# A change to a kernel

A Trainium2 kernel in raw Bass. Each change is traced through the code before it is run; then its result is given, and at the end why.

## The inputs

The reference program's inputs, by name, type and shape:

~~~text
L0_attn_a_x: float32 [1, 2048, 128]
L0_attn_a_Wq: float32 [128, 128]
L0_attn_a_Wk: float32 [128, 128]
L0_attn_a_Wv: float32 [128, 128]
L0_attn_b_Wq: float32 [128, 128]
L0_attn_b_bq: float32 [128]
L0_attn_b_Wk: float32 [128, 128]
L0_attn_b_bk: float32 [128]
L0_attn_b_Wv: float32 [128, 128]
L0_attn_b_bv: float32 [128]
L0_attn_b_Wp: float32 [128, 128]
L0_attn_b_bp: float32 [128]
L0_ffn_Wr: float32 [128, 8]
L0_ffn_br: float32 [8]
L0_ffn_W1: float32 [8, 128, 512]
L0_ffn_b1: float32 [8, 512]
L0_ffn_W2: float32 [8, 512, 128]
L0_ffn_b2: float32 [8, 128]
L1_attn_a_in_proj_w: float32 [512, 128]
L1_attn_a_conv_w: float32 [256, 1, 4]
L1_attn_a_conv_b: float32 [256]
L1_attn_a_x_proj_w: float32 [64, 256]
L1_attn_a_dt_proj_w: float32 [256, 64]
L1_attn_a_dt_proj_b: float32 [256]
L1_attn_a_A_log: float32 [256]
L1_attn_a_D: float32 [256]
L1_attn_a_out_proj_w: float32 [128, 256]
L1_attn_b_W_DQ: float32 [128, 32]
L1_attn_b_b_DQ: float32 [32]
L1_attn_b_W_UQ: float32 [32, 1024]
L1_attn_b_b_UQ: float32 [1024]
L1_attn_b_W_DKV: float32 [128, 32]
L1_attn_b_b_DKV: float32 [32]
L1_attn_b_W_UK: float32 [32, 1024]
L1_attn_b_b_UK: float32 [1024]
L1_attn_b_W_UV: float32 [32, 1024]
L1_attn_b_b_UV: float32 [1024]
L1_attn_b_W_QR: float32 [32, 256]
L1_attn_b_b_QR: float32 [256]
L1_attn_b_W_KR: float32 [128, 32]
L1_attn_b_b_KR: float32 [32]
L1_attn_b_W_O: float32 [1024, 128]
L1_attn_b_b_O: float32 [128]
L1_ffn_kernel: float32 [128, 128]
L1_ffn_bias: float32 [128]
L1_ffn_a: float32 [128, 16]
L1_ffn_b: float32 [16, 128]
L2_attn_a_W_in: float32 [128, 512]
L2_attn_a_conv_w: float32 [256, 1, 3]
L2_attn_a_conv_b: float32 [256]
L2_attn_a_W_B: float32 [256, 16]
L2_attn_a_W_C: float32 [256, 16]
L2_attn_a_A: float32 [16]
L2_attn_a_D: float32 [256]
L2_attn_a_W_out: float32 [256, 128]
L2_attn_b_wq: float32 [16, 128, 8]
L2_attn_b_bq: float32 [16, 1, 8]
L2_attn_b_wk: float32 [16, 128, 8]
L2_attn_b_bk: float32 [16, 1, 8]
L2_attn_b_wv: float32 [16, 128, 8]
L2_attn_b_bv: float32 [16, 1, 8]
L2_attn_b_wo: float32 [128, 128]
L2_attn_b_bo: float32 [128]
L2_ffn_wi: float32 [512, 128]
L2_ffn_bi: float32 [512]
L2_ffn_wo: float32 [128, 512]
L2_ffn_bo: float32 [128]
L2_ffn_lora_A: float32 [8, 16, 128]
L2_ffn_lora_B: float32 [8, 512, 16]
L2_ffn_gate_w: float32 [8, 128]
L2_ffn_gate_b: float32 [8]
L3_attn_a_Wq: float32 [128, 128]
L3_attn_a_Wk: float32 [128, 128]
L3_attn_a_Wv: float32 [128, 128]
L3_attn_a_Wkl: float32 [128, 128]
L3_attn_a_Wvl: float32 [128, 128]
L3_attn_a_haar_Wk: float32 [4, 8, 8]
L3_attn_a_haar_Wv: float32 [4, 8, 8]
L3_attn_a_haar_scale: float32 [4]
L3_attn_a_Wg: float32 [128, 256]
L3_attn_a_bg: float32 [128]
L3_attn_a_Wgo: float32 [1, 128]
L3_attn_a_bgo: float32 [1]
L3_attn_a_Wo: float32 [128, 128]
L3_attn_a_bo: float32 [128]
L3_attn_b_w_qkv: float32 [128, 384]
L3_attn_b_w_out: float32 [128, 128]
L3_attn_b_b_out: float32 [128]
L3_attn_b_mask_logits: float32 [5]
L3_ffn_gate_w: float32 [128, 8]
L3_ffn_gate_b: float32 [8]
L3_ffn_w1: float32 [8, 128, 512]
L3_ffn_b1: float32 [8, 512]
L3_ffn_w2: float32 [8, 512, 128]
L3_ffn_b2: float32 [8, 128]
~~~

## The kernel

This version passes the check below. Parts that the changes do not touch are left out, as marked.

~~~python
from contextlib import ExitStack
import numpy as np
import concourse.bass as bass
from concourse import mybir
F32 = mybir.dt.float32
BF16 = mybir.dt.bfloat16
ACT = mybir.ActivationFunctionType
ALU = mybir.AluOpType
AX = mybir.AxisListType
P = 128
T = 2048
D = 128
# ... lines 13 to 22 left out
class Chain:
    def __init__(self, eng, sem, base=0, at=0):
        self.eng, self.sem, self.base, self.n = eng, sem, base, at
    def link(self, ins):
        ins.then_inc(self.sem, 1)
        self.n += 1
        self.eng.wait_ge(self.sem, self.n + self.base)
# ... lines 30 to 46 left out
def residual_and_norm(g, pairs=None, bias=None, first=False, jobs=(), jobs_ready=None, tables_in=None, key_rows=None, router=None):
# ... lines 48 to 50 left out
    with Stage(g, "norm") as st:
# ... lines 52 to 92 left out
        with nc.Block() as block:
            @block.tensor
            def _(pe):
# ... lines 96 to 109 left out
                def project_chunk(c):
                    wait_for_chunk(c)
                    for n, (at, job, _who, _k) in enumerate(steps):
# ... lines 113 to 122 left out
                        for j, (lhsT, rhs) in enumerate(job.pairs):
# ... lines 124 to 128 left out
                for n, (ps, c, half) in enumerate(pieces if not first else ()):
                    if c >= 3:
                        pe.wait_ge(x_ready, n - 1)
                    for k, i in enumerate(range(TPC) if half is None else range(2 * half, 2 * half + 2)):
                        if pairs is None:
                            ins = pe.transpose(ps[:, tile(k)], yT[:, tile(c * TPC + i)], ident[:])
                        for j, (x, w) in enumerate(pairs or ()):
# ... lines 136 to 159 left out
            def _(dve):
# ... lines 161 to 201 left out
                if not last:
# ... lines 203 to 207 left out
                    for n, (c, _job, who, _k) in enumerate(steps):
# ... lines 209 to 212 left out
                    for n, (c, _job, who, _k) in enumerate(steps):
# ... lines 214 to 225 left out
            def _(act):
# ... lines 227 to 230 left out
                def normalize(c):
# ... lines 232 to 234 left out
                    for k, i in enumerate(others(c)):
# ... lines 236 to 239 left out
                    for k, i in enumerate(others(c)):
# ... lines 241 to 245 left out
                if not last:
# ... lines 247 to 257 left out
                    for n, (c, _job, who, _k) in enumerate(steps):
# ... lines 259 to 263 left out
                    for n, (c, _job, who, _k) in enumerate(steps):
# ... lines 265 to 275 left out
def project(g, name, jobs, weights):
    nc = g.nc
    NB = 8
    with Stage(g, name) as st:
# ... lines 280 to 287 left out
        with nc.Block() as block:
            @block.tensor
            def _(pe):
                pe.wait_ge(weights, 16)
                for n, (c, job, _w, _k) in enumerate(steps):
# ... lines 293 to 296 left out
                    for j, (lhsT, rhs) in enumerate(job.pairs):
# ... lines 298 to 301 left out
            def _(act):
                act.wait_ge(weights, 16)
                for n, (c, job, who, _k) in enumerate(steps):
# ... lines 305 to 310 left out
            def _(dve):
                dve.wait_ge(weights, 16)
                for n, (c, job, who, _k) in enumerate(steps):
# ... lines 314 to 355 left out
def route(g, mode):
    nc, W, v = g.nc, g.W, g.logits
    rows = {"gates": 24, "mask": 8, "pair": 19}[mode]
    with Stage(g, "route") as st:
# ... lines 360 to 370 left out
        with nc.Block() as block:
            @block.tensor
            def _(pe):
                pe.wait_ge(picks_ready, 1)
                for c in range(NC):
# ... lines 376 to 379 left out
                    for i in range(TPC):
                        ins = pe.transpose(turned[c % 2][:, tile(i)], packed[:, c * TPC + i, :], g.ident_bf[:])
# ... lines 382 to 439 left out
def experts(g, weights, name, b2, selector):
# ... lines 441 to 443 left out
    STEPS = NC * NF
    TURN = 2 * STEPS
    SLOTS, LAG = 4, 2
    with Stage(g, "experts") as st:
# ... lines 448 to 456 left out
        with nc.Block() as block:
            @block.sync
            def _(sp):
                for p in range(2):
                    sp.dma_start(wbuf[p][:], dram[p * P:(p + 1) * P, :]).then_inc(w_in[p], 16)
                with sp.Fori(1, E_N // 2) as k:
                    for p in range(2):
                        sp.wait_ge(w2_done, k * TURN - TURN + STEPS * (p + 1))
                        sp.dma_start(wbuf[p][:], dram[bass.ds(k * (2 * P) + p * P, P), :]).then_inc(w_in[p], 16)
            @block.tensor
            def _(pe):
# ... lines 468 to 470 left out
                with pe.Fori(0, E_N // 2) as k:
                    for n in range(TURN + LAG):
                        if n < TURN:
# ... lines 474 to 477 left out
                            if f == 0:
                                if n >= 2 * NF:
                                    pe.wait_ge(hg_ready, k * TURN + (n - NF))
                                pe.matmul(gps[n // NF % 2][:], selector[:, bass.ds(k * (2 * P) + p * P, P)],
                                          g.gateT[:, chunk(c)], start=True, stop=True)
                            if n >= 2:
                                pe.wait_ge(hr_ready, k * TURN + (n - 1))
                            pe.matmul(hps[n % 2][:], w[:, f * P:(f + 1) * P], nT[:, chunk(c)],
                                      start=True, stop=True).then_inc(h_ready, 1)
                        if n >= LAG:
                            m = n - LAG
                            p, c, f = m // STEPS, m // NF % NC, m % NF
                            pe.wait_ge(hg_ready, k * TURN + (m + 1))
# ... lines 491 to 496 left out
            def _(act):
                with act.Fori(0, E_N // 2) as k:
                    for n in range(TURN):
                        p, f = n // STEPS, n % NF
                        act.wait_ge(h_ready, k * TURN + (n + 1))
                        if n >= SLOTS:
                            act.wait_ge(hg_ready, k * TURN + (n - SLOTS + 1))
# ... lines 504 to 512 left out
            def _(dve):
                with dve.Fori(0, E_N // 2) as k:
                    for n in range(TURN):
                        dve.wait_ge(hr_ready, k * TURN + (n + 1))
                        if n >= SLOTS:
                            dve.wait_ge(w2_done, k * TURN + (n - SLOTS + 1))
# ... lines 519 to 533 left out
HEADS, DH = 16, 8
# ... lines 535 to 543 left out
def exp_steps(causal):
    if causal:
# ... lines 546 to 551 left out
    for tiles in which:
        group = []
        for j, c, place in tiles:
            group.append((n, j, c, P * (j % TPC) if causal and c == j // TPC else 0, place))
# ... lines 556 to 558 left out
def max_units(causal):
    if not causal:
# ... lines 561 to 571 left out
class HeadRows:
    def __init__(self, st, sets, fill_at, fill, doubled):
        self.fill_at, self.fill, self.doubled = fill_at, fill, doubled
        self.qs = [st.sb(f"qs{i}", [P, T], BF16) for i in range(sets)]
        self.ks = [st.sb(f"ks{i}", [P, T], BF16) for i in range(sets)]
        self.q = [st.sb(f"q{i}", [P, T], BF16) for i in range(3)]
        self.k = [st.sb(f"k{i}", [P, T], BF16) for i in range(3)]
        self.twice = [st.sb(f"twice{i}", [P, T], BF16) for i in range(2 if doubled else 0)]
        self.rows_in = [st.sem(f"rows_in{i}") for i in range(sets)]
        self.stored, self.filled = st.sem("stored"), st.sem("filled")
        self.FILLED = 16 * sets
        self.STORED = 16 * (8 if doubled else 6)
        six = ((0, 0, 0, 1, 1, 2), (0, 1, 2, 0, 1, 0))
        self.places = six if doubled else [[(i // 3, i % 3)[x] for i in range(PAIRS)] for x in range(2)]
    def fill_keys(self, eng):
        for k in self.ks:
            eng.dma_start(k[self.fill_at:self.fill_at + 3, :].rearrange("p (n k) -> p n k", k=FILL),
                          self.fill.unsqueeze(1).to_broadcast([3, T // FILL, FILL])).then_inc(self.filled, 16)
    def copy_queries(self, eng, a):
        for i, b in enumerate(self.places[0]):
            if a == b:
                eng.dma_start(self.qs[0][DH * i:DH * (i + 1), :], self.q[a][0:DH, :]).then_inc(self.rows_in[0], 16)
    def copy_keys(self, eng, a):
# ... lines 595 to 605 stand in the diff
    whole = {"q": qT, "k": kT}
    HALF = T // 2
    with Stage(g, "prepare") as st:
        vps = [st.ps(f"vps{i}", [P, CW]) for i in range(NC)]
        rest = {s: st.sb(f"rest_{s}", [P, T]) for s in "qk"}
        part = {s: [[st.sem(f"{s}_part{a}_half{i}") for i in range(2)] for a in range(3)] for s in "qk"}
        less = {s: [[st.sem(f"{s}_less{a}_half{i}") for i in range(2)] for a in range(2)] for s in "qk"}
        v_ready, v_done, two_done = (st.sem(n) for n in ("v_ready", "v_done", "two_done"))
        def half(x, i):
            return x[:, i * HALF:(i + 1) * HALF]
        def wait_for_part(eng, s, a):
            eng.wait_ge(part[s][a][0], 1)
            eng.wait_ge(part[s][a][1], 1)
        with nc.Block() as block:
            @block.tensor
            def _(pe):
                pe.wait_ge(weights, 16)
                for c in range(NC if bv is not None else 0):
                    pe.matmul(vps[c][:].rearrange("p (t d) -> p t d", d=D), g.W["ones_row"], bv[0:1, :].unsqueeze(1).to_broadcast([1, TPC, D]),
                              start=True, stop=False, skip_group_check=True)
                for i in range(NT):
                    ins = pe.matmul(vps[i // TPC][:, tile(i % TPC)], nT[:, tile(i)], Wv, start=bv is None, stop=True, skip_group_check=True)
                ins.then_inc(v_ready, 1)
            @block.vector
            def _(dve):
# ... lines 631 to 633 left out
                    for s in "qk":
                        dve.wait_ge(part[s][0][i], 1)
                        dve.tensor_tensor(half(rest[s], i), half(whole[s], i), half(parts[s][0], i), ALU.subtract).then_inc(less[s][0][i], 1)
                for i in range(2):
                    for s in "qk":
                        dve.wait_ge(part[s][1][i], 1)
                        dve.tensor_tensor(half(rest[s], i), half(rest[s], i), half(parts[s][1], i), ALU.subtract).then_inc(less[s][1][i], 1)
                dve.memset(Vt[:, :, :, DH:ROW], 1.0)
                for n, t in enumerate(twice):
                    wait_for_part(dve, "q", n + 1)
                    dve.tensor_scalar(t[:], parts["q"][n + 1][:], 2.0, None, ALU.mult).then_inc(two_done, 1)
            @block.scalar
            def _(act):
                for s in "qk":
                    act.activation(half(parts[s][0], 1), half(whole[s], 1), ACT.Identity).then_inc(part[s][0][1], 1)
                for a in (1, 2):
                    for i in range(2):
                        for s in "qk":
                            act.wait_ge(less[s][a - 1][i], 1)
                            act.activation(half(parts[s][a], i), half(rest[s], i), ACT.Identity).then_inc(part[s][a][i], 1)
                act.wait_ge(v_ready, 1)
# ... lines 655 to 667 stand in the diff
                    wait_for_part(sp, "q", a)
                    rows.copy_queries(sp, a)
                    wait_for_part(sp, "k", a)
                    rows.copy_keys(sp, a)
def load_queries(g, eng, h, a, q_rows, arrived, halves=(0, 1)):
    part = g.scratch["q_parts"][a:a + 1, h * DH:(h + 1) * DH, :]
    n, at = 3 - a, (0, 3, 5)[a] * DH
    for low in (HIGH * x for x in halves):
        eng.dma_start(q_rows[low + at:low + at + n * DH, :], part.to_broadcast([n, DH, T])).then_inc(arrived, 16)
def load_keys(g, eng, h, a, k_rows, arrived, halves=(0, 1)):
    n, at = 3 - a, (0, 3, 5)[a] * DH
    for low in (HIGH * x for x in halves):
        eng.dma_start(k_rows[low + at:low + at + n * DH, :], g.scratch["k_parts"][0:n, h * DH:(h + 1) * DH, :]).then_inc(arrived, 16)
def load_small(g, sp, h, q_rows, k_rows, arrived):
    q_dram, k_dram = g.scratch["q_parts"], g.scratch["k_parts"]
    rows = slice(h * DH, (h + 1) * DH)
    sp.dma_start(q_rows[SIX:HIGH, :], q_dram[4:5, rows, :].to_broadcast([2, DH, T])).then_inc(arrived, 16)
    sp.dma_start(k_rows[SIX:HIGH, :], k_dram[1:3, rows, :]).then_inc(arrived, 16)
    sp.dma_start(q_rows[HIGH + SIX:TWICE, :], q_dram[3, rows, :]).then_inc(arrived, 16)
    sp.dma_start(k_rows[HIGH + SIX:TWICE, :], k_dram[2, rows, :]).then_inc(arrived, 16)
SIX_IN = 16 * 12
M_IN = 16 * 5
SIX_COPIED = 16 * 12
def head_loop(g, Vt, attnT, rows, causal):
    nc = g.nc
    groups, S = exp_steps(causal)
    NG = len(groups)
    SECOND = [0] + [j for group in groups for _n, j, _c, _off, place in group if place == 4]
    SECOND_AT = 2 * DH
    units = max_units(causal)
# ... lines 698 to 707 stand in the diff
    def rows_there(h):
        return (SIX_COPIED if h % SETS == 0 else SIX_IN) + SIX_IN * (h // SETS)
    def m_there(h):
        return M_IN + (SIX_IN // 2 if h % SETS == 0 else 0) + M_IN * (h // SETS)
    with Stage(g, "heads") as st:
        sps = [st.ps(f"sps{i}", [P, CW]) for i in range(SB)]
        mps = [st.ps(f"mps{i}", [P, 2 * CW]) for i in range(2)]
        ops = st.ps("ops", [P, CW])
        pslot = [st.sb(f"p{i}", [P, CW]) for i in range(PS)]
        osb = [st.sb(f"osb{i}", [P, CW]) for i in range(2)]
        z = st.sb("z", [P, T // A])
        z2 = st.sb("z2", [P, T // A])
        more = g.yT[:, 0:T // 2]
        Vz = st.sb("Vz", [P, len(SECOND) * HEADS + 1 if causal else 1, SECOND_AT + ROW])
        v_flat = Vz[:].rearrange("p n r -> p (n r)")
        spread = st.sb("spread", [P, A, P])
        mx = [st.sb(f"mx{i}", [P, NT, 2]) for i in range(2)]
        m, mrest = st.sb("m", [P, NT]), st.sb("mrest", [P, NT])
        mparts = st.sb("mparts", [P, 3, NT], BF16)
        mT = [st.sb(f"mT{i}", [3 * NT, P], BF16) for i in range(2)]
        m_in = [st.sem(f"m_in{i}") for i in range(SETS)]
        o_out = [st.sem(f"o_out{i}") for i in range(2)]
        v_cleared, v_placed, z_joined = (st.sem(n) for n in ("v_cleared", "v_placed", "z_joined"))
        (dve_cleared, sc_ready, ex_done, pv_done, mx_ready, mx_taken, m_joined, m_split, o_copied, spread_in,
         inverted, spread_done, joined) = (st.sem(n) for n in (
             "dve_cleared", "sc_ready", "ex_done", "pv_done", "mx_ready", "mx_taken", "m_joined", "m_split",
             "o_copied", "spread_in", "inverted", "spread_done", "joined"))
        STORED = (2 * NC + (4 if causal else 0)) * 16
        def entry(h, n):
            return 1 + h * (S + 1) + n + (1 if n > TURN and h + 1 < HEADS else 0)
# ... lines 738 to 747 stand in the diff
                if causal:
                    pool.memset(Vz[:], 0.0).then_inc(v_cleared, 1)
                    pool.wait_ge(v_cleared, 1)
                    for i, j in enumerate(SECOND):
                        pool.tensor_copy(Vz[:, i * HEADS:(i + 1) * HEADS, SECOND_AT:], Vt[:, j]).then_inc(v_placed, 1)
                ch = Chain(pool, m_split)
                for h in range(HEADS):
                    pool.wait_ge(m_joined, h + 1)
                    if h:
                        pool.wait_ge(sc_ready, turned(h - 1) + 1)
                    split3(ch, pool, [mparts[:, a, :] for a in range(3)], m[:], mrest[:])
            @block.sync
            def _(sp):
                def store(sp, h):
                    if causal and h == 0:
                        sp.wait_ge(dve_cleared, 4)
                    sp.wait_ge(o_copied, h + 1)
                    for c in range(NC):
                        at = 32 * c
                        sp.dma_start(attnT[h * DH:(h + 1) * DH, chunk(c)], osb[h % 2][at:at + DH, :]).then_inc(o_out[h % 2], 16)
                        sp.dma_start(z[h * A + 2 * c:h * A + 2 * c + 2, :], osb[h % 2][at + DH:at + ROW, :]).then_inc(o_out[h % 2], 16)
                    for place, c in enumerate((3, 2) if causal else ()):
                        at = 32 * place + SECOND_AT
                        sp.dma_start(more[h * DH:(h + 1) * DH, chunk(c - 2)], osb[h % 2][at:at + DH, :]).then_inc(o_out[h % 2], 16)
                        sp.dma_start(z2[h * A + 2 * c:h * A + 2 * c + 2, :], osb[h % 2][at + DH:at + ROW, :]).then_inc(o_out[h % 2], 16)
                def put_maxima(sp, h):
                    sp.wait_ge(ex_done, turned(h) + 1)
                    sp.dma_start(qs[h % SETS][TWICE:SUM_ROWS, :], mT[h % 2][:]).then_inc(m_in[h % SETS], 16)
                def load_rows(sp, h):
                    for a in range(3):
                        load_queries(g, sp, h, a, qs[h % SETS], rows_in[h % SETS])
                        load_keys(g, sp, h, a, ks[h % SETS], rows_in[h % SETS])
                def load_products(sp, h):
# ... lines 781 to 791 stand in the diff
                    if h + 2 < HEADS:
                        if h:
                            sp.wait_ge(sc_ready, entry(h - 1, S - 1) + 1)
                        load_rows(sp, h + 2)
                        load_products(sp, h + 2)
                    if h:
                        store(sp, h - 1)
                    if h + 1 < HEADS:
                        put_maxima(sp, h + 1)
                store(sp, HEADS - 1)
                sp.wait_ge(spread_in, 16)
                for i in range(2):
                    sp.wait_ge(o_out[i], STORED * HEADS // 2)
            @block.tensor
            def _(pe):
                def max_pass(xs):
                    for x in xs:
                        h, u = divmod(x, U)
                        i, half, w, diag = units[u]
                        if u == 0:
                            pe.wait_ge(rows_in[h % SETS], rows_there(h))
                        if x >= 2:
                            pe.wait_ge(mx_taken, x - 1)
                        for b in range(0, w, CW):
                            n = min(CW, w - b)
                            low = HIGH if b and h else 0
# ... lines 818 to 828 stand in the diff
                    if e >= SB:
                        pe.wait_ge(ex_done, e - SB + 1)
                    pe.transpose(sps[e % SB][:, 0:P // 2].bitcast(BF16)[0:3 * NT, :], mparts[:].rearrange("p a t -> p (a t)"),
                                 g.ident_bf[:]).then_inc(sc_ready, 1)
                def scores(h, n, j, c, off, _place):
                    e = entry(h, n)
                    if n == 0:
                        pe.wait_ge(m_in[h % SETS], m_there(h))
                    if e >= SB:
                        pe.wait_ge(ex_done, e - SB + 1)
                    diag = causal and c == j // TPC
                    ins = pe.matmul(sps[e % SB][:, 0:CW - off], ks[h % SETS][0:SUM_ROWS, tile(j)],
                                    qs[h % SETS][0:SUM_ROWS, c * CW + off:(c + 1) * CW], start=True, stop=not diag)
                    if diag:
                        ins = pe.matmul(sps[e % SB][:, 0:P], g.ident_bf[:], g.mask_k[:], start=False, stop=True)
                    ins.then_inc(sc_ready, 1)
                def product(h, s):
                    pe.wait_ge(ex_done, entry(h, groups[s][-1][0]) + 1)
                    if s == 0:
                        if h:
                            pe.wait_ge(o_copied, h)
                        else:
                            pe.wait_ge(dve_cleared, 1)
                            if causal:
                                pe.wait_ge(v_placed, len(SECOND))
                    for n, j, c, off, place in groups[s]:
                        row = 32 * (c if place < NC else place - NC)
                        p = pslot[(h * S + n) % PS][:, 0:CW - off]
                        if causal and (s == 0 or place >= NC):
                            at = (SECOND.index(j) * HEADS + h) * (SECOND_AT + ROW) + (SECOND_AT if s == 0 else 0)
                            ins = pe.matmul(ops[row:row + SECOND_AT + ROW, off:CW], v_flat[:, at:at + SECOND_AT + ROW], p, start=(s == 0),
                                            stop=True, tile_position=(0, row), skip_group_check=True)
                        else:
                            ins = pe.matmul(ops[row:row + ROW, off:CW], Vt[:, j, h, :], p, start=(s == 0), stop=(causal or s == NG - 1),
# ... lines 863 to 873 stand in the diff
                for h in range(HEADS):
                    for s, group in enumerate(groups):
                        for tile_of in group:
                            n = tile_of[0]
                            scores(h, *tile_of)
                            while x < due(h, n):
                                both = causal and x % 2 == 0
                                max_pass([x, x + 1] if both else [x])
                                x += 2 if both else 1
                            if n == TURN and h + 1 < HEADS:
                                turn_max(h + 1)
                            while late and late[0][0] <= h * S + n - LATE:
                                product(*late.pop(0)[1])
                        late.append((h * S + group[-1][0], (h, s)))
                for _n, which in late:
                    product(*which)
                pe.wait_ge(inverted, 1)
                pe.wait_ge(spread_in, 16)
                pe.wait_ge(mx_taken, HEADS * U)
                for a in range(A):
                    at = (a % 4) * (CW // 2)
                    pe.matmul(mps[a // 4][:, at:at + CW // 2], spread[:, a, :], z[:], start=True, stop=True).then_inc(spread_done, 1)
            @block.scalar
            def _(act):
                def copy_max(h):
                    e = turned(h)
                    act.wait_ge(sc_ready, e + 1)
                    if h >= 2:
                        act.wait_ge(m_in[(h - 2) % SETS], m_there(h - 2))
                    act.activation(mT[h % 2][:], sps[e % SB][:, 0:P // 2].bitcast(BF16)[0:3 * NT, :], ACT.Identity).then_inc(ex_done, 1)
                def copy_out(h):
                    act.wait_ge(pv_done, NG * (h + 1))
# ... lines 906 to 911 stand in the diff
                for h in range(HEADS):
                    for group in groups:
                        for n, _j, _c, off, _place in group:
                            e, x = entry(h, n), h * S + n
                            act.wait_ge(sc_ready, e + 1)
                            if x >= PS:
                                old_h, old_n = divmod(x - PS, S)
                                act.wait_ge(pv_done, old_h * NG + group_of(old_n) + 1)
                            act.activation(pslot[x % PS][:, 0:CW - off], sps[e % SB][:, 0:CW - off], ACT.Exp,
                                           scale=SCALE / 2).then_inc(ex_done, 1)
                            if n == TURN and h + 1 < HEADS:
                                copy_max(h + 1)
                            if n == OUT and h:
                                copy_out(h - 1)
                copy_out(HEADS - 1)
            @block.vector
            def _(dve):
                def join_max(h):
                    dve.wait_ge(mx_taken, U * (h + 1))
                    if h:
                        dve.wait_ge(m_split, 5 * h)
                    dve.tensor_reduce(m[:], mx[h % 2][:], AX.X, ALU.max).then_inc(m_joined, 1)
                dve.memset(ops[:], 0.0).then_inc(dve_cleared, 1)
                for i in range(2):
                    dve.memset(mx[i][:], -3e38).then_inc(dve_cleared, 1)
                dve.wait_ge(dve_cleared, 3)
                if causal:
                    dve.memset(z2[:], 0.0).then_inc(dve_cleared, 1)
                for x in range(HEADS * U):
                    h, u = divmod(x, U)
# ... lines 942 to 950 stand in the diff
                    dve.wait_ge(o_out[i], STORED * HEADS // 2)
                if causal:
                    dve.tensor_tensor(z[:], z[:], z2[:], ALU.add).then_inc(z_joined, 1)
                    dve.wait_ge(z_joined, 1)
                dve.reciprocal(z[:], z[:]).then_inc(inverted, 1)
                if causal:
                    dve.tensor_tensor(attnT[:, T // 2:], attnT[:, T // 2:], more, ALU.add).then_inc(z_joined, 1)
                    dve.wait_ge(z_joined, 2)
                for c in range(NC):
                    dve.wait_ge(spread_done, 2 * c + 2)
                    dve.tensor_tensor(attnT[:, chunk(c)], attnT[:, chunk(c)], mps[c // 2][:, (c % 2) * CW:(c % 2 + 1) * CW],
                                      ALU.mult).then_inc(joined, 1)
def plain_attention(g):
    W, ready = g.W, g.loaded["L2b"]
    with ExitStack() as mem:
        Vt = mem.enter_context(g.nc.sbuf_tensor("L2b_v", [P, NT, HEADS, ROW], F32))
        rows = HeadRows(mem.enter_context(Stage(g, "head_rows")), SETS, TWICE, g.minus[0:3, :], True)
        with ExitStack() as inner:
            qT = inner.enter_context(g.nc.sbuf_tensor("L2b_qT", [P, T], F32))
            kT = inner.enter_context(g.nc.sbuf_tensor("L2b_kT", [P, T], F32))
            residual_and_norm(g, *g.pending, jobs=[Job(qT, [(W["L2b_wq"], g.nT)], W["L2b_bq"]),
# ... lines 972 to 975 left out
        head_loop(g, Vt, attnT, rows, causal=False)
        residual_and_norm(g, [(attnT, W["L2b_wo"])], W["L2b_bo"], router=(W["L2f_gw"], W["L2f_gb"], g.loaded["L2f"]))
def rotary_attention(g):
    nc, W, ready = g.nc, g.W, g.loaded["L0b"]
    with ExitStack() as mem:
        Vt = mem.enter_context(nc.sbuf_tensor("L0b_v", [P, NT, HEADS, ROW], F32))
        rows = HeadRows(mem.enter_context(Stage(g, "head_rows")), SETS, TWICE, g.minus[0:3, :], True)
# ... lines 983 to 1010 left out
        head_loop(g, Vt, attnT, rows, causal=True)
        residual_and_norm(g, [(attnT, W["L0b_Wp"])], W["L0b_bp"], router=(W["L0f_Wr"], W["L0f_br"], g.loaded["L0f"]))
N_FREQ = DH // 2 + 1
def filtered_attention(g):
    nc, W, ready = g.nc, g.W, g.loaded["L3b"]
    with ExitStack() as mem:
        Vt = mem.enter_context(nc.sbuf_tensor("L3b_v", [P, NT, HEADS, ROW], F32))
        rows = HeadRows(mem.enter_context(Stage(g, "head_rows")), SETS, TWICE, g.minus[0:3, :], True)
# ... lines 1019 to 1047 left out
        head_loop(g, Vt, attnT, rows, causal=False)
# ... lines 1049 to 1125 left out
def softplus(g, x, spare):
    nc = g.nc
    with Stage(g, "softplus") as st:
        abs_ready, tail_ready, done = st.sem("abs_ready"), st.sem("tail_ready"), st.sem("done")
        n = x[0].shape[1]
        with nc.Block() as block:
            @block.vector
            def _(dve):
                for i, (a, s) in enumerate(zip(x, spare)):
# ... lines 1135 to 1137 left out
                for i, (a, s) in enumerate(zip(x, spare)):
# ... lines 1139 to 1141 left out
            def _(act):
                for i, (a, s) in enumerate(zip(x, spare)):
# ... lines 1144 to 1147 left out
def clipped_scan(g, e, u_both, states):
    nc = g.nc
    with Stage(g, "clipped") as st:
# ... lines 1151 to 1161 left out
        with nc.Block() as block:
            @block.scalar
            def _(act):
# ... lines 1165 to 1168 left out
                for i in range(2):
                    for kind, out in enumerate((low, high)):
                        act.activation(out[:, i], bound[:, kind, i].rearrange("p t b -> p b t"), ACT.Identity).then_inc(bound_there, 1)
            @block.vector
            def _(dve):
# ... lines 1174 to 1198 left out
                while d < NBLK:
# ... lines 1200 to 1484 left out
def latent_attention(g):
    nc, W, ready, nT = g.nc, g.W, g.loaded["L1b"], g.nT
    with Stage(g, "mla_mem") as mem:
# ... lines 1488 to 1544 left out
        with Stage(g, "mla_join") as st:
# ... lines 1546 to 1548 left out
            z_in, pc_in, inverted, stored, spread, done = (st.sem(n) for n in ("z_in", "pc_in", "inverted", "stored", "spread", "done"))
            A, size = W["L2a_A"], st.sb("size", [N_STATE, 1])
            sized, on_act, soft = st.sem("sized"), st.sem("on_act"), st.sem("soft")
            zd, zrd = g.scratch["z"][0:MLA_H, :], g.scratch["zr"][0:MLA_H, :]
            with nc.Block() as block:
                @block.sync
                def _(sp):
                    sp.dma_start(z[:], zd.rearrange("h (a b) -> (h a) b", b=NZ)).then_inc(z_in, 16)
                    for i in range(2):
                        sp.dma_start(pc[i][:], g.scratch["pc"][i * P:(i + 1) * P, :]).then_inc(pc_in, 16)
                    sp.wait_ge(inverted, 1)
                    sp.dma_start(zrd.rearrange("h (a b) -> (h a) b", b=NZ), z[:]).then_inc(stored, 16)
                    sp.wait_ge(stored, 16)
# ... lines 1562 to 1593 left out
def latent_head_loop(g, cq, keys, mrow, minus, Vt, L):
    nc = g.nc
    S = NT * 2
    U = NT * 2
    RING = 3
    SLOTS = 6
    SUMS = 4
    FIRST, LAST = SUMS + 2, 24
    TURNED = 28
    with Stage(g, "latent_heads") as st:
# ... lines 1604 to 1616 left out
        (L_ready, q_ready, q_copied, sc_ready, ex_done, pv_done, added_even, added_odd, z_done, mx_ready, mx_taken, m_split,
         m_turned, m_copied, o_copied, z_copied, o_out, dve_done, dve_cleared) = (st.sem(n) for n in (
             "L_ready", "q_ready", "q_copied", "sc_ready", "ex_done", "pv_done", "added_even", "added_odd", "z_done",
             "mx_ready", "mx_taken", "m_split", "m_turned", "m_copied", "o_copied", "z_copied", "o_out", "dve_done", "dve_cleared"))
        pc_dram, z_dram = g.scratch["pc"], g.scratch["z"]
        ADDS = S // 2 - 1
        MAPS = 32
        def due(p):
            return max(0, min(U, -(-(p - FIRST + 1) * U // (LAST - FIRST + 1))))
        def slot(p, h):
            return pslot[(S * h + p) % SLOTS]
        def taken(eng, p, h):
            eng.wait_ge(added_odd if p % 2 else added_even, ADDS * h + max(1, p // 2))
        def query_bank(h, c):
            return ops if h == 0 and c % 2 else misc
        def score_number(p, h):
            return U + h * (S + U) + p + (due(p - 1) if h + 1 < MLA_H else 0)
        def max_number(u, h):
            step = next(p for p in range(S) if u < due(p))
            return u if h == 0 else U + (h - 1) * (S + U) + step + 1 + u
        def bank(number, x):
            return ring[2 * (number % RING) + x]
        freed = {score_number(p, h): (ex_done, 2 * (S * h + p + 1)) for h in range(MLA_H) for p in range(S)}
        freed.update({max_number(u, h): (mx_taken, 2 * (U * h + u + 1)) for h in range(MLA_H) for u in range(U)})
        assert sorted(freed) == list(range(MLA_H * (S + U)))
        with nc.Block() as block:
            @block.sync
            def _(sp):
                def store(sp, h):
                    sp.wait_ge(o_copied, h + 1)
                    for c in range(NC):
                        q = DC * c
                        sp.dma_start(pc_dram[h * DC:(h + 1) * DC, chunk(c)], osb[0][q:q + DC, :]).then_inc(o_out, 16)
                    sp.wait_ge(z_copied, h + 1)
                    for c in range(NC):
                        q = DC * c
                        sp.dma_start(z_dram[h:h + 1, chunk(c)], osb[1][q:q + 1, :]).then_inc(o_out, 16)
                for h in range(MLA_H):
# ... lines 1655 to 1657 left out
                    if h:
                        store(sp, h - 1)
                store(sp, MLA_H - 1)
                sp.wait_ge(o_out, 32 * NC * MLA_H)
            @block.gpsimd
            def _(pool):
                for h in range(MLA_H):
                    for p in range(2, S):
                        if p == 2 and h:
                            pool.wait_ge(z_done, h)
                        pool.wait_ge(ex_done, 2 * (S * h + p) + 2)
# ... lines 1669 to 1679 left out
            def _(pe):
# ... lines 1681 to 1690 left out
                def max_pair(u, h):
# ... lines 1692 to 1697 left out
                    for x in range(2):
                        half = slice(KC * x, KC * (x + 1))
                        pe.matmul(bank(number, x)[:], qc[h % 2][half, tile(i)], keys[half, chunk(2 * (u % 2) + x)],
                                  start=True, stop=True).then_inc(mx_ready, 1)
                def turn_max(h):
                    pe.wait_ge(m_split, h + 1)
                    pe.wait_ge(q_copied, NC * h + NC)
                    pe.transpose(tps, mparts[:].rearrange("p a t -> p (a t)"), g.ident_bf[:]).then_inc(m_turned, 1)
# ... lines 1706 to 1719 left out
                def product(j, h):
                    pe.wait_ge(ex_done, 2 * (S * h + 2 * j + 2))
# ... lines 1722 to 1743 left out
                for u in range(U):
                    max_pair(u, 0)
                turn_max(0)
                for h in range(MLA_H):
                    more = h + 1 < MLA_H
                    u = 0
                    for p in range(S):
# ... lines 1751 to 1755 left out
                        if more and FIRST - 1 <= p < FIRST - 1 + NC:
                            make_query(h + 1, p - FIRST + 1)
                        if more and u < due(p):
# ... lines 1759 to 1762 left out
                        while more and u < due(p):
# ... lines 1764 to 1770 left out
            def _(act):
# ... lines 1772 to 1782 left out
                for h in range(MLA_H):
                    more = h + 1 < MLA_H
                    for p in range(S):
                        n = S * h + p
                        for x in range(2):
                            act.wait_ge(sc_ready, 2 * n + x + 1)
                            if x == 0 and n >= SLOTS:
                                old_h, old_p = (n - SLOTS) // S, (n - SLOTS) % S
# ... lines 1791 to 1794 left out
                        if more and FIRST - 1 <= p < FIRST - 1 + NC:
                            take_query(h + 1, p - FIRST + 1)
# ... lines 1797 to 1799 left out
            def _(dve):
# ... lines 1801 to 1804 left out
                def maximum(h, w):
                    n = 2 * U * h + w
                    dve.wait_ge(mx_ready, n + 1)
                    dve.tensor_reduce(mx[:, w // NC, w % NC:w % NC + 1], bank(max_number(w // 2, h), w % 2)[:], AX.X, ALU.max).then_inc(mx_taken, 1)
                def split_max(h):
                    dve.wait_ge(mx_taken, 2 * U * (h + 1))
# ... lines 1811 to 1813 left out
                    assert ch.n == LINKS
# ... lines 1815 to 1827 left out
                for w in range(2 * U):
                    maximum(0, w)
                split_max(0)
                for h in range(MLA_H):
                    more = h + 1 < MLA_H
                    for p in range(S):
# ... lines 1834 to 1840 left out
                        if more:
                            for w in range(2 * due(p - 1), 2 * due(p)):
# ... lines 1843 to 1848 left out
SLOT = 256
WIDE = P + WINDOW
LEVELS = 4
def load_nine(g, sp, h, q_rows, k_rows, arrived):
    q_dram, k_dram = g.scratch["q_parts"], g.scratch["k_parts"]
    rows = slice(h * DH, (h + 1) * DH)
# ... lines 1855 to 1860 left out
LOCAL_SETS = 4
def local_head_loop(g, Vt, attnT, rows_of):
    nc = g.nc
    G = NC
    SETS4, AHEAD, TURN, N = LOCAL_SETS, 4, 1, HEADS * NC
    qs, ks, rows_in = rows_of.qs, rows_of.ks, rows_of.rows_in
    def rows_there(h):
        return (NINE_COPIED if h % SETS4 == 0 else NINE_IN) + NINE_IN * (h // SETS4)
    with Stage(g, "local_heads") as st:
        sps = [st.ps(f"sps{i}", [P, TPC, SLOT]) for i in range(2)]
        mps = st.ps("mps", [P, TPC, SLOT])
# ... lines 1872 to 1882 left out
        (dve_cleared, sc_ready, ex_done, pv_done, mx_ready, mx_taken, m_split, m_turned, m_copied, o_copied, spread_in,
         inverted, spread_done, joined) = (st.sem(n) for n in (
             "dve_cleared", "sc_ready", "ex_done", "pv_done", "mx_ready", "mx_taken", "m_split", "m_turned",
# ... lines 1886 to 1890 left out
        with nc.Block() as block:
            @block.gpsimd
            def _(pool):
                def store(pool, h):
                    pool.wait_ge(o_copied, h + 1)
                    rows = attnT[h * DH:(h + 1) * DH, :].rearrange("r (x c t) -> r c x t", x=G, c=TPC)
                    for c in range(TPC):
                        at = 32 * c
                        pool.dma_start(rows[:, c], osb[h % 2][at:at + DH, :].rearrange("r (x t) -> r x t", x=G)).then_inc(o_out[h % 2], 16)
                    pool.dma_start(z[h * NC:(h + 1) * NC, :], osb[h % 2][DH:P:32, :]).then_inc(o_out[h % 2], 16)
                ch = Chain(pool, m_split)
                for h in range(HEADS):
# ... lines 1903 to 1906 left out
                    if h >= 2:
                        store(pool, h - 2)
                for h in (HEADS - 2, HEADS - 1):
                    store(pool, h)
            @block.sync
            def _(sp):
                def load(sp, h):
                    load_nine(g, sp, h, qs[h % SETS4], ks[h % SETS4], rows_in[h % SETS4])
# ... lines 1915 to 1918 left out
                sp.wait_ge(rows_of.stored, rows_of.STORED)
# ... lines 1920 to 1933 left out
            def _(pe):
                def max_group(n):
                    h, x = divmod(n, G)
                    q, k = qs[h % SETS4], ks[h % SETS4]
                    if x == 0:
                        pe.wait_ge(rows_in[h % SETS4], rows_there(h))
                    if n:
                        pe.wait_ge(mx_taken, n)
                    for c in (0, 2):
                        pe.matmul(mps[:, c:c + 2, 0:WIDE], g.ident_bf[:], masks["query_first" if n % G == c == 0 else "query"][:],
                                  start=True, stop=False)
                    for c in range(TPC):
                        i = TPC * x + c
                        own = slice(WINDOW if i == 0 else 0, WIDE)
                        ins = pe.matmul(mps[:, c, own], q[0:PAIRS * DH, tile(i)], k[0:PAIRS * DH, max(P * i - WINDOW, 0):P * (i + 1)],
                                        start=False, stop=(c % 2 == 1))
                    ins.then_inc(mx_ready, 1)
                def turn_max(h):
# ... lines 1952 to 1956 left out
                    pe.transpose(turn_place(h), mparts[:].rearrange("p a t -> p (a t)"), g.ident_bf[:]).then_inc(m_turned, 1)
                def scores(h, x):
# ... lines 1959 to 1965 left out
                    for c in (0, 2):
                        pe.matmul(s[:, c:c + 2, 0:WIDE], g.ident_bf[:], masks["key_first" if x == c == 0 else "key"][:], start=True, stop=False)
# ... lines 1968 to 1992 left out
                for n in range(G + 1, G + AHEAD):
                    max_group(n)
                for n in range(N):
                    h, x = divmod(n, G)
                    scores(h, x)
                    if n + G + AHEAD < N:
                        max_group(n + G + AHEAD)
                    if x == TURN and h + 1 < HEADS:
# ... lines 2001 to 2010 left out
            def _(act):
# ... lines 2012 to 2024 left out
                for n in range(N):
# ... lines 2026 to 2032 left out
                    if x == TURN and h + 1 < HEADS:
# ... lines 2034 to 2036 left out
            def _(dve):
                for o in ops:
                    dve.memset(o[:], 0.0).then_inc(dve_cleared, 1)
                for n in range(N):
# ... lines 2041 to 2043 left out
                    dve.wait_ge(mx_ready, n + 1)
                    dve.tensor_reduce(m[h % 2][:, TPC * x:TPC * (x + 1)], mps[:, :, 0:WIDE], AX.X, ALU.max).then_inc(mx_taken, 1)
# ... lines 2046 to 2064 left out
STEPS = CALLS * NT
# ... lines 2066 to 2068 left out
def global_inputs(g, qp, qtok, ntok, Wc, w):
    nc, nT, W = g.nc, g.nT, g.W
    with Stage(g, "global_in") as st:
# ... lines 2072 to 2079 left out
        with nc.Block() as block:
            @block.tensor
            def _(pe):
# ... lines 2083 to 2089 left out
                for level in range(LEVELS):
                    if level % 2 == 0:
                        pe.wait_ge(n_copied, level // 2 + 1)
                    for x, (base, haar) in enumerate((("L3a_WkO", 2 * level), ("L3a_WvO", 2 * level + 1))):
# ... lines 2094 to 2134 left out
def linear_levels(g, qp, qtok, ntok, Wc, tri, means, own_head, fixed_in, glob):
    nc, nT = g.nc, g.nT
    with Stage(g, "linear") as st:
# ... lines 2138 to 2140 left out
        mps = st.ps("mps", [P, CW])
# ... lines 2142 to 2166 left out
        with nc.Block() as block:
            @block.tensor
            def _(pe):
                def mean_group(G):
# ... lines 2171 to 2173 left out
                    for i in range(TPC):
                        ins = pe.matmul(mps[:, tile(i)], ntok[:, tile(TPC * c + i)], means[:, level - 1, :], start=True, stop=True)
# ... lines 2176 to 2232 left out
            def _(act):
# ... lines 2234 to 2256 left out
                def copy_mean(G):
# ... lines 2258 to 2260 left out
                    act.activation(mean[G % 2][:], mps[:], ACT.Identity).then_inc(mean_copied, 1)
# ... lines 2262 to 2408 left out
def hale_attention(g):
    nc, nT, W, ready = g.nc, g.nT, g.W, g.loaded["L3a"]
    with Stage(g, "hale_mem") as mem:
        local = mem.sb("local", [P, T])
        with Stage(g, "hale_masks") as masks:
# ... lines 2414 to 2416 left out
            with Stage(g, "hale_qk") as st:
# ... lines 2418 to 2426 left out
                with nc.Block() as block:
                    @block.vector
                    def _(dve):
                        dve.wait_ge(mask_in, 16)
                        for n, t in enumerate(g.local.values()):
# ... lines 2432 to 2463 left out
SCRATCH = [("q_parts", (5, P, T), BF16), ("k_parts", (3, P, T), BF16),
           ("z", (MLA_H, T), F32), ("zr", (MLA_H, T), F32), ("pc", (2 * P, T), F32)]
def layout(a):
    groups = {}
    def put(group, name, rows):
        rows = np.asarray(rows)
# ... lines 2470 to 2499 left out
    for i, n in enumerate(("wq", "wk", "wv")):
# ... lines 2501 to 2580 left out
    before = p > w + (P - WINDOW)
# ... lines 2582 to 2633 left out
def shape_constants():
# ... lines 2635 to 2637 left out
    c["mask_q"] = np.where(np.arange(P)[None, :] > np.arange(P)[:, None], NEG, 0.0)
    c["mask_k"] = c["mask_q"].T
# ... lines 2640 to 2653 left out
def build(nc, x_dram, group_dram, shapes, consts_dram, const_cols, big, out_dram, scratch):
    g = Globals()
    g.nc, g.out_dram, g.big, g.scratch, g.stage_count = nc, out_dram, big, scratch, 0
    with ExitStack() as ctx:
# ... lines 2658 to 2674 left out
        for name, rows, cols in const_cols:
# ... lines 2676 to 2681 left out
        g.ident_bf, g.pick24 = sb("ident_bf", [P, P], BF16), sb("pick24_bf", [P, E_N * P], BF16)
        g.pick8 = sb("pick8_bf", [P, E_N * P], BF16)
        g.mask_q, g.mask_k = sb("mask_q_bf", [P, P], BF16), sb("mask_k_bf", [P, P], BF16)
# ... lines 2685 to 2696 left out
        with nc.Block() as block:
            @block.vector
            def _(dve):
# ... lines 2700 to 2709 left out
                dve.tensor_copy(g.ident_bf[:], g.ident)
                for i, t in enumerate((*g.pair_rows, g.pair_sum)):
                    dve.tensor_copy(t[0:32, :], g.W["pair"][:, i * P:(i + 1) * P])
                dve.tensor_copy(g.mask_q[:], g.W["mask_q"])
# ... lines 2714 to 2726 left out
        for n, sublayer in enumerate(SUBLAYERS):
# ... lines 2728 to 2741 left out
def kernel(**inputs):
# ... lines 2743 to 2747 left out
    def external(name, array):
        arrays[name] = np.ascontiguousarray(array)
        return nc.dram_tensor(name, arrays[name].shape, F32, kind="ExternalInput").ap()
# ... lines 2751 to 2755 left out
        for _, rows in members:
# ... lines 2757 to 2769 left out
    scratch = {name: nc.dram_tensor(f"scratch_{name}", shape, dt).ap() for name, shape, dt in SCRATCH}
    out = nc.dram_tensor("out_x", (P, T), F32, kind="ExternalOutput").ap()
    build(nc, x, group_dram, shapes, consts_dram, const_cols, big, out, scratch)
    r = run_bass_kernel_spmd(nc, [arrays], core_ids=[0])
    return r.results[0]["out_x"].reshape(P, NT, D).transpose(1, 0, 2).reshape(1, T, D)
~~~

## The check

Each version is built for the chip and then run in the instruction-level simulator with its race detector on. The run must end, and the outputs must be finite and agree with the reference within bounds. A version can fail by a data race, a semaphore race, a deadlock, NaN or inf, wrong values, a read of memory that it has not written, or a refusal by the build. The simulator fills memory that was never written with NaN and refuses most reads of bytes that still belong to an earlier tile.

## Change 1, to the kernel above

~~~diff
--- before.py
+++ after.py
@@ -595,11 +595,12 @@
         for i, b in enumerate(self.places[1]):
             if a == b:
                 eng.dma_start(self.ks[0][DH * i:DH * (i + 1), :], self.k[a][0:DH, :]).then_inc(self.rows_in[0], 16)
-    def store_part(self, g, eng, a):
-        eng.dma_start(g.scratch["q_parts"][a], self.q[a][:]).then_inc(self.stored, 16)
-        eng.dma_start(g.scratch["k_parts"][a], self.k[a][:]).then_inc(self.stored, 16)
-    def store_twice(self, g, eng, n):
-        eng.dma_start(g.scratch["q_parts"][3 + n], self.twice[n][:]).then_inc(self.stored, 16)
+    def store(self, g, eng):
+        for a in range(3):
+            eng.dma_start(g.scratch["q_parts"][a], self.q[a][:]).then_inc(self.stored, 16)
+            eng.dma_start(g.scratch["k_parts"][a], self.k[a][:]).then_inc(self.stored, 16)
+        for a, t in enumerate(self.twice):
+            eng.dma_start(g.scratch["q_parts"][3 + a], t[:]).then_inc(self.stored, 16)
 def prepare_heads(g, qT, kT, Vt, Wv, bv, weights, rows):
     nc, nT = g.nc, g.nT
     doubled, parts, twice = rows.doubled, {"q": rows.q, "k": rows.k}, rows.twice
@@ -655,13 +656,11 @@
                 for c in range(NC):
                     act.activation(Vt[:, c * TPC:(c + 1) * TPC, :, 0:DH], vps[c][:].rearrange("p (t h d) -> p t h d", t=TPC, d=DH),
                                    ACT.Identity).then_inc(v_done, 1)
-                for a in range(3):
+                if not doubled:
                     for s in "qk":
-                        wait_for_part(act, s, a)
-                    rows.store_part(g, act, a)
-                for n in range(len(twice)):
-                    act.wait_ge(two_done, n + 1)
-                    rows.store_twice(g, act, n)
+                        for a in range(3):
+                            wait_for_part(act, s, a)
+                    rows.store(g, act)
             @block.sync
             def _(sp):
                 for a in range(3):
@@ -698,10 +697,11 @@
     U = len(units)
     SB, PS = 3, 12
     AHEAD = 8
+    FIRST, WAIT = (0, 8) if causal else (4, 0)
     TURN = S - 7
     LATE = 4 if causal else 6
     BURST = 2
-    OUT = 6
+    OUT = 4 if causal else 6
     A = P // HEADS
     N = HEADS * S
     qs, ks, rows_in = rows.qs, rows.ks, rows.rows_in
@@ -738,10 +738,14 @@
         def turned(h):
             return 0 if h == 0 else 2 + (h - 1) * (S + 1) + TURN
         def due(h, n):
-            return min(HEADS * U, U + AHEAD + h * U + (n + 1) * U // (S * BURST) * BURST)
+            steady = min(HEADS * U, U + AHEAD + h * U + (n + 1) * U // (S * BURST) * BURST)
+            if h:
+                return steady
+            begun = max(0, n + 1 - WAIT)
+            return min(steady, U + FIRST + begun * (U - FIRST) // ((TURN - 5 - WAIT) * BURST) * BURST)
         def group_of(n):
             return next(j for j, gr in enumerate(groups) if gr[0][0] <= n <= gr[-1][0])
-        assert U + AHEAD + (TURN - 4) * U // S >= 2 * U
+        assert due(0, TURN) >= 2 * U
         with nc.Block() as block:
             @block.gpsimd
             def _(pool):
@@ -781,11 +785,11 @@
                     load_small(g, sp, h, qs[h % SETS], ks[h % SETS], m_in[h % SETS])
                 sp.wait_ge(rows.filled, rows.FILLED)
                 sp.wait_ge(rows.stored, rows.STORED)
-                load_rows(sp, 1)
                 for a in range(3):
                     load_queries(g, sp, 0, a, qs[0], m_in[0], (1,))
                     load_keys(g, sp, 0, a, ks[0], m_in[0], (1,))
                 load_products(sp, 0)
+                load_rows(sp, 1)
                 load_products(sp, 1)
                 sp.dma_start(spread[:], g.big["head_spread"].rearrange("p (a q) -> p a q", q=P)).then_inc(spread_in, 16)
                 for h in range(HEADS):
@@ -818,11 +822,12 @@
                             ins = pe.matmul(mps[x % 2][:, b:b + n], qs[h % SETS][low:low + SIX, tile(i)],
                                             ks[h % SETS][low:low + SIX, 1024 * half + b:1024 * half + b + n],
                                             start=True, stop=not (diag and b + n == w))
+                        if not diag:
+                            ins.then_inc(mx_ready, 1)
                     for x in xs:
                         _i, _half, w, diag = units[x % U]
                         if diag:
-                            ins = pe.matmul(mps[x % 2][:, w - P:w], g.ident_bf[:], g.mask_q[:], start=False, stop=True)
-                    ins.then_inc(mx_ready, len(xs))
+                            pe.matmul(mps[x % 2][:, w - P:w], g.ident_bf[:], g.mask_q[:], start=False, stop=True).then_inc(mx_ready, 1)
                 def turn_max(h):
                     e = turned(h)
                     pe.wait_ge(m_split, 5 * (h + 1))
@@ -863,11 +868,11 @@
                                             tile_position=(0, row), skip_group_check=causal)
                     ins.then_inc(pv_done, 1)
                 x = 0
-                while x < U + 3:
+                while x < U + FIRST // 2:
                     max_pass([x])
                     x += 1
                 turn_max(0)
-                while x < U + AHEAD:
+                while x < U + FIRST:
                     max_pass([x])
                     x += 1
                 late = []
@@ -906,6 +911,8 @@
                     if h >= 2:
                         act.wait_ge(o_out[h % 2], STORED * (h // 2))
                     act.activation(osb[h % 2][:], ops[:], ACT.Identity).then_inc(o_copied, 1)
+                act.wait_ge(rows_in[0], SIX_COPIED)
+                rows.store(g, act)
                 copy_max(0)
                 act.wait_ge(ex_done, 1)
                 act.dma_start(qs[0][TWICE:SUM_ROWS, :], mT[0][:]).then_inc(m_in[0], 16)
@@ -942,9 +949,11 @@
                     i, half, w, _d = units[u]
                     if u == 0 and h >= 2:
                         dve.wait_ge(m_joined, h - 1)
+                    if u == 0 and h == 1:
+                        join_max(0)
                     dve.wait_ge(mx_ready, x + 1)
                     dve.tensor_reduce(mx[h % 2][:, i, half:half + 1], mps[x % 2][:, 0:w], AX.X, ALU.max).then_inc(mx_taken, 1)
-                    if u == 0 and h:
+                    if u == 0 and h >= 2:
                         join_max(h - 1)
                 join_max(HEADS - 1)
                 for i in range(2):
~~~

### Trace

1. The hunks, in diff order.
 - `store_part` and `store_twice` become one `store`: 6 DMAs plus one per `twice` tile, all on `stored`.
 - `prepare_heads`, scalar queue: the stores stay only if `not doubled`; the `two_done` waits go.
 - Constants: `FIRST, WAIT`, and `OUT` 4 when causal.
 - `due` gets a head-0 ramp; the assert changes.
 - `load_rows(sp, 1)` moves after `load_products(sp, 0)`.
 - `max_pass`: `mx_ready` rises by 1 per unit, at the last plain matmul if not diagonal, at the mask matmul if diagonal.
 - PE prologue bounds become `U + FIRST // 2` and `U + FIRST`.
 - Scalar queue in `head_loop`: wait `rows_in[0]`, then `rows.store`.
 - Vector: `join_max(0)` moves ahead of the wait for unit U.

2. Store count. `doubled` gives 3·2 + 2 = 8 DMAs, 128, and `STORED = 16 * 8`. Not doubled gives 6, 96, which also matches. All three printed `head_loop` callers build `HeadRows(..., True)`, so each stores once, in `head_loop`; a non-doubled set stores in `prepare_heads` after waiting on every part. No store is lost or doubled.

3. Are the bytes that `store` now reads written and alive? `rows` is entered on `mem`, which outlives `head_loop`. For q and k parts, the scalar queue waits `rows_in[0] >= SIX_COPIED` = 192. `places` holds six query and six key entries, so 12 copies × 16 = 192, and sync issues each copy after `wait_for_part`. The wait therefore covers all parts transitively. The `twice` tiles come from the vector engine in the earlier Block. Their explicit `two_done` wait is gone, so the order rests on the end of that Block. The `dve.memset(Vt[...], 1.0)` there has no increment at all, yet Vt is read in `head_loop`; the Block boundary is what orders such a write, and it covers `twice` equally.

4. Can another increment meet the 192? With `load_rows(sp, h + 2)` run at h = 0 without a wait on PE, there must be at least three sets. The next user of `rows_in[0]` is therefore a later head. All sync loads come after `sp.wait_ge(rows.stored, rows.STORED)`, which needs the scalar stores, which follow this wait. The count is exact.

5. Startup cycle? Scalar waits on copies issued in the previous Block, then issues stores. Sync waits on `stored` and loads head 0 products, then head 1 rows. PE head 0 maxima need only `rows_in[0]` = 192. Moving `load_rows(sp, 1)` changes which loads are issued first; `rows_in[1]` and `m_in[0]` are separate semaphores. `m_there(0)` = 80 + 96 = 176: four small loads, one mT and six upper-half loads, 11 × 16. It closes.

6. Causal prologue. The key tiles give S = 16 + 12 + 8 + 4 = 40, TURN = 33. The unit list is left out; widths up to 1024 suggest 8 + 16 = 24 units, so U = 24. FIRST = 0, so PE issues units 0 to 23 and then `turn_max(0)`, which waits `m_split >= 5`. Would the vector engine sit in the wait for unit 24 and never join? The new `if u == 0 and h == 1: join_max(0)` precedes `wait_ge(mx_ready, x + 1)` and needs only `mx_taken` 24, its own count. Pool then splits and PE proceeds.

7. Plain prologue. S = 64, U = 32, TURN = 57, FIRST = 4. PE issues up to 34, turns, then reaches 36. Unit 32 waits `rows_in[1]` = 192 from sync, available after the stores. `mx[1]` is separate from `mx[0]`, which `join_max(0)` read.

8. Does head 1's turn get its data? `join_max(1)` now runs after the first unit of head 2, so x = 2U must be issued by n = TURN.
 - Causal, n = 33: steady 24 + 8 + 34·24//80·2 = 52; ramp 24 + 26·24//40·2 = 54. The minimum 52 exceeds 48, so unit 48 goes out.
 - Plain, n = 57: steady 40 + 58·32//128·2 = 68; ramp 36 + 58·28//104·2 = 66. The minimum 66 exceeds 64.
 - Last trip of head 0: causal 56, plain 70; head 1 continues at 56 and 72. Later heads use the old formula, capped at HEADS·U.
 Unit 2U needs `rows_in[2]`, which sync loads at h = 0 before it blocks in `put_maxima`. No cycle.

9. `max_pass` pairs. Causal bounds are now all even (24, then even bursts), so every pair starts on an even x. Does `mx_ready >= x + 1` still mean that unit x is complete?
 - Diagonal with diagonal: both masks increment in order.
 - Plain then diagonal: the plain unit increments first, the mask second.
 - Diagonal then plain: the plain unit would increment first, and vector would read `mps[x % 2]` before the mask.
 The third case needs a diagonal unit at an even place before a plain one. In natural order, tiles 0 to 7 are eight diagonal units, then each tile gives half 0 (1024 wide, plain) and half 1 (diagonal), from even unit 8. That order is safe. Lines 561 to 571, which fix the order, are left out.

10. Bank conflict from the earlier increment? Vector may read `mps[0]` while PE writes `mps[1]`; each spans 1024 fp32, two whole banks of 512 by the Trainium skill's PSUM page, so they share none. Unit x + 2 still waits `mx_taken >= x + 1`. The increment rides on the matmul, and the TensorE page states that matmuls complete in program order, so it covers the first 512-column piece as well.

11. `OUT = 4`, causal. The last product of head h − 1 has late index h·40 − 1 and is popped when n ≥ 3, LATE being 4. Scalar reaches `copy_out(h - 1)` after the exp of n = 4, needing score 4. `product(h, 0)` waits `o_copied` h, and can be popped no earlier than n = 4, after `scores(h, 4)` is issued. Scalar can thus finish exp 4 and copy out. The `o_out` wait concerns head h − 3, stored by sync a turn earlier. It closes.

12. Scratch DRAM: stores now land later, but every read in this loop waits `stored`, and earlier heads' loads were awaited by PE through `rows_in` and `m_in`.

13. Forecast. No fault follows from the printed lines. The riskiest new access is the vector reduce of a diagonal unit in a mixed pair; it is closed for the natural order by the mask carrying the second increment, with the unit list itself unprinted. The moved read of `twice` is closed by the Block boundary. A pass is expected; a data race is the alternative if a pair holds a diagonal unit before a plain one.

Verdict before the run: it passes the check (chance of passing: 77 in 100).

### Result

The version passed the check. It also gave the right result on a Trainium2 chip.

## Why change 1 passed

A near version deadlocked:

~~~text
DeadlockException: Deadlock detected!
simulate(): machine quiescent with 45 timeline(s) still parked — deadlock:
  core 0 I-1779: parked on SemWait { wait: SyncWait { sync_type: semaphore, id: 178, ant_name: Some("9_heads_m_joined"), wait_mode: sem_ge_imm, wait_value: Some(1), wait_reg: None }, receive_overhead_ns: 35 }
  core 0 I-2017: parked on SemWait { wait: SyncWait { sync_type: semaphore, id: 174, ant_name: Some("9_heads_ex_done"), wait_mode: sem_ge_imm, wait_value: Some(36), wait_reg: None }, receive_overhead_ns: 0 }
[cut]
~~~

From that version to this one:

~~~diff
--- before.py
+++ after.py
@@ -950,7 +950,9 @@
                     if u == 0 and h >= 2:
                         dve.wait_ge(m_joined, h - 1)
+                    if u == 0 and h == 1:
+                        join_max(0)
                     dve.wait_ge(mx_ready, x + 1)
                     dve.tensor_reduce(mx[h % 2][:, i, half:half + 1], mps[x % 2][:, 0:w], AX.X, ALU.max).then_inc(mx_taken, 1)
-                    if u == 0 and h:
+                    if u == 0 and h >= 2:
                         join_max(h - 1)
                 join_max(HEADS - 1)
~~~

The tightest place is the causal start. With `FIRST, WAIT = (0, 8) if causal else (4, 0)`, the tensor queue issues only units 0 to U − 1 before `turn_max(0)`, which waits `m_split` at 5. Pool splits only after `pool.wait_ge(m_joined, h + 1)`, and `m_joined` first rises, to 1, in `join_max(0)`.

The near version called `join_max(0)` after the reduce of unit U, behind `dve.wait_ge(mx_ready, x + 1)`. The tensor queue would issue unit U only after `turn_max(0)`: a cycle of vector, tensor and Pool. The new `if u == 0 and h == 1:` runs `join_max(0)` before that wait, and it needs only `mx_taken` at U, which the vector engine supplies itself.

The message fits. The parked wait on `m_joined` for 1 is likely Pool's. The `ex_done` wait for 36 is likely `put_maxima(sp, 1)`: `turned(1) + 1` = 2 + 33 + 1, so TURN is 33 and S is 40, the causal layer. The plain layer would wait for 60. The message is cut, and the lines shown do not include the tensor or vector waits.

The kernel before the change also joined after unit U, but `while x < U + 3` issued that unit before the turn. The deciding rule is in-order issue: an engine blocked in a wait issues nothing behind it.

The trace in hindsight. The forecast was right. Step 6 decided it: it asked whether the vector engine would stall on unit 24 and closed that with the moved `join_max(0)`, the one difference from the near version. Step 13 named the mixed pair of maxima as the riskiest access instead; the deadlock was the nearer danger.



Step 6's S = 40 and TURN = 33 agree with the message's 36; U = 24 and step 9's unit order rested on left-out lines. The pass settles step 9's doubt for the simulator: no pair was reduced before its mask in that run. It likewise supports steps 3 and 11, on the `twice` tiles and the earlier `copy_out`.

To carry over. When a change shortens a prologue that issues work ahead, check whether a consumer's in-order queue still waits for a later unit before it does the step on which the producer's next wait depends.
